# A change to a kernel

A Trainium2 kernel in raw Bass. Each change is traced through the code before it is run; then its result is given, and at the end why.

## The inputs

From the reference program:

~~~python
kernel_name = 'mk_gnn_preln_d1_gnn_r8_ca77dd'
_drawn_inputs = setup_inputs
def setup_inputs(seed: int=0):
    np.random.seed(seed)
    _w = jnp.asarray
    def _rec_inputs():
        import jax
        import jax.numpy as jnp
        _gk = jax.random.key(seed)
        x = -0.000202 + 1 * jax.random.normal(jax.random.fold_in(_gk, 1), (6250, 128), jnp.float32)
        src = jax.random.randint(jax.random.fold_in(_gk, 2), (200000,), 0, 6250, jnp.int32)
        dst = jnp.minimum((6250 * jax.random.uniform(jax.random.fold_in(_gk, 3), (200000,)) ** 2.0).astype(jnp.int32), 49999)
        _o = jnp.argsort(dst, stable=True)
        src = src[_o]
        dst = dst[_o]
        edge_attr_20 = jax.random.uniform(jax.random.fold_in(_gk, 11), (200000, 20), jnp.float32, 0.0, 1)
        edge_weight1 = jax.random.uniform(jax.random.fold_in(_gk, 13), (200000, 1), jnp.float32, 0.0, 1)
        return (x, src, dst, edge_attr_20, edge_weight1)
    x, src, dst, edge_attr_20, edge_weight1 = _rec_inputs()
    def _L0_gnn_setup():
        import jax, jax.numpy as jnp
        import numpy as np
        N_ATOMS = 6250
        N_PAIRS = 200000
        F = 128
        NF = 128
        RBF = 20
        LOG2 = float(np.log(2.0))
        def shifted_softplus(x):
            return jax.nn.softplus(x) - LOG2
        key = jax.random.key(seed)
        ks = jax.random.split(key, 12)
        inv = lambda n: 1.0 / np.sqrt(n)
        return {'atomic_embedding': jax.random.normal(ks[0], (N_ATOMS, F), jnp.float32), 'pair_indices': jax.random.randint(ks[1], (2, N_PAIRS), 0, N_ATOMS, jnp.int32), 'f_ij': jax.random.uniform(ks[2], (N_PAIRS, RBF), jnp.float32), 'f_ij_cutoff': jax.random.uniform(ks[3], (N_PAIRS, 1), jnp.float32), 'W_in': jax.random.normal(ks[4], (F, NF), jnp.float32) * inv(F), 'W_f1': jax.random.normal(ks[5], (RBF, NF), jnp.float32) * inv(RBF), 'b_f1': jnp.zeros((NF,), jnp.float32), 'W_f2': jax.random.normal(ks[6], (NF, NF), jnp.float32) * inv(NF), 'b_f2': jnp.zeros((NF,), jnp.float32), 'W_o1': jax.random.normal(ks[7], (NF, F), jnp.float32) * inv(NF), 'b_o1': jnp.zeros((F,), jnp.float32), 'W_o2': jax.random.normal(ks[8], (F, F), jnp.float32) * inv(F), 'b_o2': jnp.zeros((F,), jnp.float32)}
    _L0_gnn_all = _L0_gnn_setup()
    _L0_gnn_in = {k: v for k, v in _L0_gnn_all.items() if k in ('W_in', 'W_f1', 'b_f1', 'W_f2', 'b_f2', 'W_o1', 'b_o1', 'W_o2', 'b_o2')}
    del _L0_gnn_all
    return {'x': x, 'src': src, 'dst': dst, 'edge_attr_20': edge_attr_20, 'edge_weight1': edge_weight1, 'L0_gnn_W_in': _L0_gnn_in['W_in'], 'L0_gnn_W_f1': _L0_gnn_in['W_f1'], 'L0_gnn_b_f1': _L0_gnn_in['b_f1'], 'L0_gnn_W_f2': _L0_gnn_in['W_f2'], 'L0_gnn_b_f2': _L0_gnn_in['b_f2'], 'L0_gnn_W_o1': _L0_gnn_in['W_o1'], 'L0_gnn_b_o1': _L0_gnn_in['b_o1'], 'L0_gnn_W_o2': _L0_gnn_in['W_o2'], 'L0_gnn_b_o2': _L0_gnn_in['b_o2']}
def setup_inputs(seed=0):
    import zlib
    import numpy as np
    out = dict(_drawn_inputs(seed))
    spreads = {'L0_gnn_b_f1': (0.0, 0.1),
     'L0_gnn_b_f2': (0.0, 0.1),
     'L0_gnn_b_o1': (0.0, 0.1),
     'L0_gnn_b_o2': (0.0, 0.1)}
    factors = {}
    for name, (base, spread) in spreads.items():
        noise = np.random.default_rng([zlib.crc32(name.encode()), seed]).standard_normal(out[name].shape)
        drawn = base * np.exp(spread * noise) if base else spread * noise
        out[name] = jnp.asarray(drawn.astype(out[name].dtype))
    for name, factor in factors.items():
        out[name] = (out[name] * factor).astype(out[name].dtype)
    return out
~~~

## The kernel

This version passes the check below. Parts that the changes do not touch are left out, as marked.

~~~python
from contextlib import ExitStack
import math
import concourse.bass as bass
from concourse import mybir
P = 128
T = 4
CE = P * T
W = 42
KW = 3 * W
U = 16
ON_PE = (3, 7, 11, 15)
BINS = 16
CAP = 64
FIRST_PEELED = 2
SLOTS = 4
FW = P + 1
def gnn_kernel(nc, x, src, src_cols, dst, dst_cols, attr_cols, cutoff_cols, W_in, W_f1, b_f1, W_f2, b_f2, W_o1, b_o1, W_o2, b_o2, out):
    fp32, bf16, fp16, i32, i16 = (mybir.dt.float32, mybir.dt.bfloat16, mybir.dt.float16, mybir.dt.int32, mybir.dt.int16)
    ALU, ACT, AX = mybir.AluOpType, mybir.ActivationFunctionType, mybir.AxisListType
    N, F = x.shape
    NCH, HALVES, RBF, HALF = attr_cols.shape
    assert HALVES == 2 and HALF == CE // 2 and RBF <= 32 and F == P
    G = -(-NCH // P)
    rows_of = [min(P, NCH - g * P) for g in range(G)]
    NB = -(-N // P)
    NLAST = N - (NB - 1) * P
    NQ = -(-NB // 4)
    EB = 3
    NPC = -(-NB // EB)
    assert NLAST == P or (NB % 4 == 1 and NB % EB == 1)
    ACC_ROWS = -(-(N + P) // (10 * P)) * 10 * P
    LN2 = math.log(2.0)
    NU = NCH // U
    NPE = NU * len(ON_PE)
    NL = NB * P // BINS
    JT = BINS * CAP // P
    PC = 3 * F + 2
    NQU = len(ON_PE)
    assert NU >= FIRST_PEELED + 2 and NL <= 512 and NPE % 4 == 0 and NQU % SLOTS == 0 and JT == 2 * SLOTS and F == P
    acc = [nc.dram_tensor(f"acc{t}", (ACC_ROWS, F), fp32, kind="Internal").ap() for t in range(T)]
    xw_parts = nc.dram_tensor("xw_parts", (3, N, F), fp32, kind="Internal").ap()
    src_rows = nc.dram_tensor("src_rows", (NCH, CE), i16, kind="Internal").ap()
    dst_rows = nc.dram_tensor("dst_rows", (NCH, CE), bf16, kind="Internal").ap()
    ctx = ExitStack()
    with ctx:
        def sb(name, shape, dt=fp32):
            return ctx.enter_context(nc.sbuf_tensor(name, shape, dt))
        def sem(name):
            return ctx.enter_context(nc.semaphore(name))
        def high_half(words):
            return words.bitcast(bf16).rearrange("p (n two) -> p n two", two=2)[:, :, 1]
        ident = sb("ident", [P, P])
        ones = sb("ones", [P, P])
        ones_bf = sb("ones_bf", [P, P], bf16)
        column_no = sb("column_no", [P, P])
        row_no = sb("row_no", [P, 1])
        is_row = sb("is_row", [P, 3])
        weight = sb("weight", [P, 1])
        weight_limit = sb("weight_limit", [P, 1])
        weight_bits = sb("weight_bits", [P, 1], i32)
        later_bf = sb("later_bf", [P, P], bf16)
        counting = sb("counting", [P, BINS * CAP], fp16)
        spare_row = sb("spare_row", [P, 1])
        w_in = sb("w_in", [P, F])
        w_f1 = sb("w_f1", [64 + RBF, F])
        w_f2 = sb("w_f2", [P, F])
        w_o1 = sb("w_o1", [P, F])
        w_o2 = sb("w_o2", [P, F])
        bf1 = sb("bf1", [P, 1])
        bf1_negative = sb("bf1_negative", [P, 1])
        bf1_less_ln2 = sb("bf1_less_ln2", [P, P])
        bo1 = sb("bo1", [P, 1])
        bo1_negative = sb("bo1_negative", [P, 1])
        bo1_less_ln2 = sb("bo1_less_ln2", [P, P])
        bf2_row = sb("bf2_row", [P, F])
        bo2_row = sb("bo2_row", [P, F])
        bf2_hi = sb("bf2_hi", [P, F], bf16)
        bf2_mid = sb("bf2_mid", [P, F], bf16)
        bf2_rest = sb("bf2_rest", [P, F])
        bf2_sum = sb("bf2_sum", [P, F])
        bf2_parts = sb("bf2_parts", [P, T, F], bf16)
        stats = sb("stats", [P, NB, 6])
        meanvar = sb("meanvar", [P, NB, 2])
        std = sb("std", [P, NB])
        rstd = sb("rstd", [P, NB])
        region1 = sb("region1", [P, max(3 * G * CE, BINS * NL)])
        src_int = region1[:, 0:NCH * T].bitcast(i32).rearrange("p (c t) -> p c t", t=T)
        dst_f = region1[:, G * CE:2 * G * CE].rearrange("p (g e) -> p g e", g=G)
        accT = region1[:, 0:BINS * NL].rearrange("p (b l) -> p b l", b=BINS)
        pe_src, local_i, bit_i = (region1[:, 2 * G * CE + k * NPE * T:2 * G * CE + (k + 1) * NPE * T].bitcast(i32).rearrange("p (n t) -> p n t", t=T) for k in range(3))
        bin_f = region1[:, 2 * G * CE + 3 * NPE * T:2 * G * CE + 4 * NPE * T].rearrange("p (n t) -> p n t", t=T)
        assert 4 * NPE * T <= G * CE
        region2 = sb("region2", [P, max(NB * F, 4 * T * EB * F, 14 * CE + 6 * T)])
# ... lines 94 to 99 left out
        region3 = sb("region3", [P, max(2 * G * CE, T * BINS * CAP, T * NPE * BINS // 2)])
# ... lines 101 to 114 left out
        ZB = 10
        assert ACC_ROWS // P % ZB == 0
        NZ = ACC_ROWS // P // ZB
# ... lines 118 to 133 left out
        widest = sb("widest", [1, 2])
        narrow = sb("narrow", [1, 1])
        in_order = sb("in_order", [1, 1], i32)
        digits = sb("digits", [P, NPE, T, 2])
        rank = sb("rank", [P, T, NPE])
        place_col = sb("place_col", [P, NPE, T])
        rank_max = sb("rank_max", [P, 1])
        attrT = sb("attrT", [64 + RBF, 4, CE // 2])
        dst_b = sb("dst_b", [P, 4, CE], bf16)
        src_b = sb("src_b", [P, 4, CE], i16)
        xwin = sb("xwin", [P, 4, F])
        dst_now = sb("dst_now", [P, 4, T], i32)
        onehot = sb("onehot", [P, 2, CE], bf16)
        moved = sb("moved", [P, 4, T])
        target = sb("target", [P, 4, T], i32)
        ps_all = ctx.enter_context(nc.psum_tensor("ps", [P, 8, 512], fp32))
        ps = [ps_all[:, i, :] for i in range(8)]
        hidden_ps = ps_all[:, 4:6, 0:CE // 2]
        sums_ps = [ps[0][:, t * FW:(t + 1) * FW] for t in range(T - 1)] + [ps[5][:, CE // 2:CE // 2 + FW]]
        binned_ps = ps[1]
        s_xs = [sem(f"x_loaded{k}") for k in range(4)]
        s_w = sem("weights_loaded")
        s_chunks = [sem("src_loaded"), sem("dst_loaded")]
        s_cols = sem("src_columns_loaded")
        s_cut = sem("cutoff_columns_loaded")
        s_iota = sem("iota_done")
        s_const = sem("constants_ready")
        s_zero = sem("zeros_ready")
        s_accz = sem("accumulators_cleared")
        s_var = sem("variance_ready")
        s_std = sem("std_ready")
        s_chain = sem("dve_chain")
        s_norm = sem("normed_ready")
        s_tr = sem("hT_in_psum")
        s_hT = sem("hT_ready")
        s_xw = sem("xw_in_psum")
        s_part = [sem(f"xw_part{k}_ready") for k in range(3)]
        s_parts = [sem("xw_parts_stored_even"), sem("xw_parts_stored_odd")]
        s_shift = sem("bo1_less_ln2_ready")
        s_bias = sem("bias_sums_in_psum")
        s_biasr = sem("bias_rows_ready")
        s_src16 = sem("src_rows_16_ready")
        s_rel = sem("dst_rows_relative_ready")
        s_rows = sem("chunk_rows_stored")
        s_chf = sem("chunk_rows_float_ready")
        s_col = sem("columns_ready")
        s_diag = sem("diagonals_ready")
        s_bps = sem("bases_in_psum")
        s_base = sem("bases_ready")
        s_inbin = sem("bins_ready")
        s_rkps = sem("ranks_in_psum")
        s_rank = sem("ranks_ready")
        s_rmax = sem("rank_maxima_ready")
        s_rmps = sem("rank_maxima_in_psum")
        s_flag = sem("order_flag_ready")
        s_attr = [sem(f"attr_loaded{k}") for k in range(4)]
        s_dstb = [sem(f"dst_rows_loaded{k}") for k in range(4)]
        s_srcb = [sem(f"src_rows_loaded{k}") for k in range(4)]
        s_xwin = [sem(f"window_loaded{k}") for k in range(4)]
        s_dnow = [sem(f"dst_now_loaded{k}") for k in range(4)]
        s_gath = [sem(f"rows_gathered{k}") for k in range(4)]
        s_scat = [sem(f"scattered{t}") for t in range(T)]
        s_last_sum = sem("last_sums_ready")
        s_hp = sem("hidden_in_psum")
        s_size = sem("hidden_size_ready")
        s_exp = sem("hidden_exp_ready")
        s_log = sem("hidden_log_ready")
        s_h = sem("hidden_ready")
        s_oh = sem("onehot_ready")
        s_same = sem("same_ready")
        s_wcol = sem("message_weights_ready")
        s_last = sem("last_x_reloaded")
        s_go = sem("pool_may_go")
        s_sp_go = sem("sync_may_go")
        s_moved = sem("moved_ready")
        s_idx = sem("targets_ready")
        s_xgp = sem("xg_in_psum")
        s_xg = sem("xg_ready")
        s_fp = sem("filter_in_psum")
        s_msg = sem("message_ready")
        s_sp = sem("sums_in_psum")
        s_s = sem("sums_ready")
        s_place = sem("places_ready")
        s_mid = sem("payload_middle_ready")
        s_pay = sem("payload_ready")
        s_binps = sem("binned_in_psum")
        s_binned = sem("binned_ready")
        s_node = sem("in_node_ready")
        s_dense = sem("node_sums_in_psum")
        s_accT = sem("node_sums_added")
        s_accz_T = sem("node_sums_cleared")
        s_ald = [sem(f"acc_loaded{k}") for k in range(4)]
        s_add01 = sem("acc_0_1_added")
        s_add23 = sem("acc_2_3_added")
        s_add = sem("acc_added")
        s_tp = sem("totalT_in_psum")
        s_t = sem("totalT_ready")
        s_o1 = sem("out_hidden_in_psum")
        s_so = sem("out_size_ready")
        s_eo = sem("out_exp_ready")
        s_lo1 = sem("out_log_ready")
        s_o1s = sem("out_hidden_ready")
        s_o2 = sem("out_in_psum")
        s_o = sem("out_ready")
        s_ost = [sem("out_stored_even"), sem("out_stored_odd")]
        s_res = sem("residual_ready")
        def quad(q):
            b = range(4 * q, min(4 * q + 4, NB))
            return b, (NLAST if b[-1] == NB - 1 and NLAST < P else P)
        def piece(q):
            return range(EB * q, min(EB * q + EB, NB))
        def stores_until(q_end, h):
            return len(range(h, q_end, 2))
        x_pieces = [range(k * NB // 4, (k + 1) * NB // 4) for k in range(4)]
        quads_stored = [len(range(h, NQ, 2)) for h in range(2)]
        def halves(columns):
            return columns.rearrange("p (r c) -> p r c", r=2)
        def known(c):
            return type(c) is int
        def on_pe(u, k):
            return k % U in ON_PE and (not known(u) or 0 <= u * U + k < NU * U)
        def exists(u, k):
            return not known(u) or 0 <= u * U + k < NCH
        def pool_chunk(u, k):
            return exists(u, k) and not on_pe(u, k)
        def pe_until(u, k):
            if known(u):
                return sum(1 for c in range(min(u * U + k + 1, NU * U)) if c % U in ON_PE)
            q, r = divmod(k, U)
            return (u + q) * len(ON_PE) + sum(1 for n in ON_PE if n <= r)
        def pool_until(u, k):
            if known(u):
                return max(0, min(u * U + k + 1, NCH)) - pe_until(u, k)
            q, r = divmod(k, U)
            return (u + q) * (U - len(ON_PE)) + (r + 1 - sum(1 for n in ON_PE if n <= r))
        def wait(eng, semaphore, value):
            if CUR[0] and value <= 0:
                raise RuntimeError("NONPOSITIVE " + str(value))
            if not known(value) or value > 0:
                eng.wait_ge(semaphore, value)
        def after(eng, semaphore, u, k):
            wait(eng, semaphore, u * U + k + 1)
        def after_slot(eng, semaphores, u, k, dmas=1):
            if not known(u) or u * U + k >= 0:
                wait(eng, semaphores[k % 4], (u * (U // 4) + k // 4 + 1) * 16 * dmas)
        def src_rows_until(u, k):
            if known(u):
                return sum(1 for c in range(k % 4, u * U + k + 1, 4) if c % U not in ON_PE or c >= NU * U)
            q, r = divmod(k, U)
            ours = [n for n in range(k % 4, U, 4) if n not in ON_PE]
            return (u + q) * len(ours) + sum(1 for n in ours if n <= r)
        BINNED_AT = {4: (0,), 5: (1, 2), 6: (3, 4), 7: (5, 6), 8: (7,)}
        NODES_AT = ((5, 0, (3, 2)), (6, 0, (1, 0)), (7, 1, (3, 2)), (8, 1, (1, 0)))
        DENSE_AT = ((7, 0), (9, 1))
        ADDED_AT = ((8, 0), (10, 1))
        LAST_DENSE = NU * U - U + ON_PE[-1] + DENSE_AT[-1][0]
        EXTRA = 2 * (SLOTS - 1)
        def tile_of(kk_slot, i):
            return (2 * kk_slot + i) % JT
        def binnings(u, k):
            jobs = []
            for off in sorted(BINNED_AT, reverse=True):
                if (k - off) % U in ON_PE and on_pe(u, k - off):
                    jobs += [(pe_until(u, k - off) - 1, ON_PE.index((k - off) % U) % SLOTS, i) for i in BINNED_AT[off]]
            return jobs
        def dense_jobs(u, k, table, lag):
            jobs = []
            for off, i, *more in sorted(table, reverse=True):
                if (k - off) % U in ON_PE and on_pe(u, k - off):
                    jobs.append((pe_until(u, k - off) - 1, ON_PE.index((k - off) % U) % SLOTS, i, *more))
            if known(u):
                e = u * U + k - LAST_DENSE - 1 - lag
                if 0 <= e < EXTRA:
                    jobs.append((NPE + e // 2, e // 2, e % 2, *[(3, 2, 1, 0) for _ in table[0][2:]]))
            return jobs
        def holds(kk, d):
            return not known(kk) or 0 <= kk - d < NPE
        def nodes_until(kk, i):
            if known(kk):
                return sum(sum(1 for d in range(SLOTS) if holds(q, d)) * (2 if q < kk else i + 1) for q in range(kk + 1))
            return kk * (2 * SLOTS) + SLOTS * (i + 1) - SLOTS * (SLOTS - 1)
        def hybrid_steps(eng, step):
            for k in (-2, -1):
                step(0, k)
            for u in range(FIRST_PEELED):
                for k in range(U):
                    step(u, k)
            CUR[0] = 1
            for k in range(U):
                step(FIRST_PEELED, k)
            CUR[0] = 0
            for turn in range(1, NU - FIRST_PEELED - 1):
                for k in range(U):
                    step(turn + FIRST_PEELED, k)
            for c in range((NU - 1) * U, max(NCH + 2, LAST_DENSE + EXTRA + 3)):
                step(c // U, c % U)
        def general_steps(eng, step):
            turns = (NCH - 2 - 6) // 4
            for i in range(-2, 6):
                step(i, i % 4)
            with eng.Fori(0, turns) as turn:
                for j in range(4):
                    step(turn * 4 + (6 + j), (6 + j) % 4)
            for i in range(6 + turns * 4, NCH + 2):
                step(i, i % 4)
        def there(c):
            return not known(c) or 0 <= c < NCH
        def past(eng, semaphore, c, per=1):
            if not known(c) or c >= 0:
                eng.wait_ge(semaphore, c * per + per)
        def past_slot(eng, semaphores, c, slot, dmas=1):
            if not known(c) or c >= 0:
                eng.wait_ge(semaphores[slot], (c - slot) * (4 * dmas) + 16 * dmas)
        def both(eng, value_of, hybrid, general):
            eng.wait_ge(s_flag, 1)
            flag = value_of()
            with eng.If(flag == 1):
                hybrid()
            with eng.Else():
                general()
        CUR = [0]
        block = ctx.enter_context(nc.Block())
        @block.sync
        def _(sp):
            def load_nodes(k):
                b = x_pieces[k]
                whole = b if b[-1] < NB - 1 or NLAST == P else b[:-1]
                sp.dma_start(xs[:, whole[0]:whole[-1] + 1, :],
                             x[whole[0] * P:(whole[-1] + 1) * P, :].rearrange("(b p) f -> p b f", p=P)).then_inc(s_xs[k], 16)
                if len(whole) < len(b):
                    sp.dma_start(xs[0:NLAST, NB - 1, :], x[(NB - 1) * P:N, :]).then_inc(s_xs[k], 16)
            def load_chunks(k):
                tile = chunk_i[:, k]
                for g in range(G):
                    r = rows_of[g]
                    sp.dma_start(tile[0:r, g, :], (src, dst)[k][g * P:g * P + r, :]).then_inc(s_chunks[k], 16)
# ... lines 370 to 379 left out
            def clear(t, k):
                sp.dma_start(acc[t].rearrange("(k p r) f -> k p (r f)", p=P, r=ZB)[k], zeros).then_inc(s_accz, 16)
# ... lines 382 to 384 left out
            def store_rows(semaphore, a, tile):
                for g in range(G):
                    sp.wait_ge(semaphore, g + 1)
                    sp.dma_start(a[g * P:g * P + rows_of[g], :], tile[0:rows_of[g], g, :]).then_inc(s_rows, 16)
# ... lines 389 to 408 left out
            def after_parts():
                for h in range(2):
                    sp.wait_ge(s_parts[h], 16 * 3 * quads_stored[h])
            def load_attr(c, slot):
                for r in range(2):
                    sp.dma_start(attrT[64 * r:64 * r + RBF, slot, :],
                                 attr_cols[bass.ds(c, 1), r, :, :].rearrange("o k e -> k (o e)")).then_inc(s_attr[slot], 16)
            def reload_nodes():
                whole = NB if NLAST == P else NB - 1
                sp.dma_start(xs[:, 0:whole, :], x[0:whole * P, :].rearrange("(b p) f -> p b f", p=P)).then_inc(s_last, 16)
                if NLAST < P:
                    sp.dma_start(xs[0:NLAST, NB - 1, :], x[(NB - 1) * P:N, :]).then_inc(s_last, 16)
            def hybrid_loads():
                def step(u, k):
                    n, slot = k + 2, (k + 2) % 4
                    if exists(u, n):
                        c = u * U + n
                        after(sp, s_hp, u, n - 4)
                        sp.sem_inc(s_sp_go, 1)
                        load_attr(c, slot)
                        after(sp, s_oh, u, n - 4)
                        sp.sem_inc(s_sp_go, 1)
                        sp.dma_start(dst_b[:, slot, :], dst_rows[bass.ds(c, 1), :].to_broadcast([P, CE])).then_inc(s_dstb[slot], 16)
                    if pool_chunk(u, n):
                        wait(sp, s_same, pool_until(u, n - 4))
                        sp.sem_inc(s_sp_go, 1)
                        sp.dma_start(src_b[:, slot, :], src_rows[bass.ds(u * U + n, 1), :].to_broadcast([P, CE])).then_inc(s_srcb[slot], 16)
                    n, slot = k + 1, (k + 1) % 4
                    if exists(u, n):
                        base = sp.value_load(base_row[0:1, bass.ds(u * U + n, 1)], min_val=0, max_val=N - W)
                        after(sp, s_xgp, u, n - 4)
                        sp.sem_inc(s_sp_go, 1)
                        if known(u) and u * U + n == 0:
                            after_parts()
                        sp.dma_start(xwin[0:KW, slot, :], xw_parts[:, bass.ds(base, W), :]).then_inc(s_xwin[slot], 16)
# ... lines 444 to 450 left out
                def step(i, m):
                    c, slot = i + 2, (m + 2) % 4
                    if there(c):
                        past(sp, s_hp, c - 4)
                        sp.sem_inc(s_sp_go, 1)
                        load_attr(c, slot)
                        past(sp, s_same, c - 4)
                        sp.sem_inc(s_sp_go, 1)
                        sp.dma_start(src_b[:, slot, :], src_rows[bass.ds(c, 1), :].to_broadcast([P, CE])).then_inc(s_srcb[slot], 16)
                        past_slot(sp, s_gath, c - 4, slot, T)
                        sp.sem_inc(s_sp_go, 1)
                        sp.dma_start(dst_now[:, slot, :], dst_cols[:, bass.ds(c, 1), :].rearrange("p o t -> p (o t)")).then_inc(s_dnow[slot], 16)
# ... lines 463 to 494 left out
            def scatter(t, slot):
                pool.sem_inc(s_go, 1)
                nc.gpsimd.indirect_dma_start(
                    out=acc[t], out_offset=bass.IndirectOffsetOnAxis(ap=target[:, slot, t:t + 1], axis=0),
                    in_=summed[:, slot, t, 0:F], in_offset=None,
                    compute_op=ALU.add).then_inc(s_scat[t], 16)
            def hybrid_scatters():
                def step(u, k):
                    n = k - 1
                    if pool_chunk(u, n):
                        wait(pool, s_idx, pool_until(u, n))
                        wait(pool, s_s, pool_until(u, n))
                        for t in range(T):
                            wait(pool, s_scat[t], 16 * (pool_until(u, n) - 1))
                            scatter(t, n % 4)
# ... lines 510 to 513 left out
                def step(i, m):
                    c, slot = i + 1, (m + 1) % 4
                    if there(c):
                        past(pool, s_xg, c - 4)
                        past_slot(pool, s_dnow, c, slot)
                        pool.sem_inc(s_go, 1)
                        for t in range(T):
                            nc.gpsimd.indirect_dma_start(
                                out=gathered[:, slot, t, :], out_offset=None, in_=xw_parts[0],
                                in_offset=bass.IndirectOffsetOnAxis(ap=dst_now[:, slot, t:t + 1], axis=0)).then_inc(s_gath[slot], 16)
                    c, slot = i - 1, (m - 1) % 4
                    if there(c):
                        past(pool, s_idx, c)
                        past(pool, s_s, c)
                        for t in range(T):
                            past(pool, s_scat[t], c - 1, 16)
                            scatter(t, slot)
# ... lines 531 to 560 left out
            def relu(q):
                blocks, last = quad(q)
                w = (len(blocks) - 1) * P + last
                act.wait_ge(s_tr, q + 1)
                if q >= 2:
                    act.wait_ge(s_xw, q - 1)
                nc.scalar.activation(hT[:, q % 2, 0:w], ps[q % 2][:, 0:w], ACT.Relu).then_inc(s_hT, 1)
# ... lines 568 to 581 left out
            def softplus(z, bias, a, steps, value):
                nc.scalar.activation(a, z, ACT.Abs, bias=bias).then_inc(steps[0], 1)
                act.wait_ge(steps[0], value)
                nc.scalar.activation(a, a, ACT.Exp, scale=-1.0).then_inc(steps[1], 1)
                act.wait_ge(steps[1], value)
                nc.scalar.activation(a, a, ACT.Ln, bias=1.0).then_inc(steps[2], 1)
            def take_sums(slot):
                nc.scalar.activation(summed[:, slot, T - 1, :], sums_ps[T - 1], ACT.Copy).then_inc(s_last_sum, 1)
                nc.scalar.activation(summed[:, slot, 0:T - 1, :].rearrange("p t c -> p (t c)"), ps[0][:, 0:(T - 1) * FW], ACT.Copy).then_inc(s_s, 1)
# ... lines 591 to 598 left out
                def step(u, k):
                    jobs = binnings(u, k)
                    n = k + 1
                    if exists(u, n):
                        after(act, s_hp, u, n)
                        after(act, s_h, u, n - 2)
                        softplus(hidden_ps, bf1[:, 0:1], halves(hidden_exp[:, n % 2, :]), (s_size, s_exp, s_log), u * U + n + 1)
                    for job in jobs[:1]:
                        take_binned(*job)
                    n = k
                    if exists(u, n):
                        after(act, s_xgp, u, n)
                        after(act, s_msg, u, n - 2)
                        for t in range(T):
                            last = nc.scalar.activation(xg[:, n % 2, t * F:(t + 1) * F], ps[3][:, t * F:(t + 1) * F], ACT.Copy,
                                                        scale=cut_col[:, bass.ds(u * U + n, 1), t])
                        last.then_inc(s_xg, 1)
                    for job in jobs[1:]:
                        take_binned(*job)
                    n = k - 1
                    if pool_chunk(u, n):
                        wait(act, s_sp, pool_until(u, n))
                        for t in range(T):
                            wait(act, s_scat[t], 16 * pool_until(u, n - 4))
                        wait(act, s_moved, pool_until(u, n - 4))
                        take_sums(n % 4)
                hybrid_steps(act, step)
            def general_evacuations():
                def step(i, m):
                    c, odd = i + 1, (m + 1) % 2
                    if there(c):
                        past(act, s_hp, c)
                        past(act, s_h, c - 2)
                        softplus(hidden_ps, bf1[:, 0:1], halves(hidden_exp[:, odd, :]), (s_size, s_exp, s_log), c + 1)
                    c, slot, odd = i, m, m % 2
                    if there(c):
                        past_slot(act, s_gath, c, slot, T)
                        past(act, s_msg, c - 2)
                        for t in range(T):
                            last = nc.scalar.activation(xg[:, odd, t * F:(t + 1) * F], gathered[:, slot, t, :], ACT.Copy,
                                                        scale=cut_col[:, bass.ds(c, 1), t])
                        last.then_inc(s_xg, 1)
                    c, slot = i - 1, (m - 1) % 4
                    if there(c):
                        past(act, s_sp, c)
                        for t in range(T):
                            past(act, s_scat[t], c - 4, 16)
                        past(act, s_moved, c - 4)
                        take_sums(slot)
# ... lines 648 to 664 left out
        def _(dve):
            chain = [0]
            def link(ins):
                chain[0] += 1
                ins.then_inc(s_chain, 1)
                dve.wait_ge(s_chain, chain[0])
            V = nc.vector
            V.memset(ones[:, :], 1.0)
            V.memset(ones_bf[:, :], 1.0)
            dve.wait_ge(s_iota, 3)
            V.tensor_scalar(ident[:, :], column_no[:, :], row_no[:, 0:1], None, ALU.is_equal)
            link(V.tensor_scalar(weight_bits[:, :], row_no[:, 0:1], -1.0, 127.0 + 63.0, ALU.mult, ALU.add))
            link(V.tensor_scalar(weight[:, :].bitcast(i32), weight_bits[:, :], 23, None, ALU.logical_shift_left))
# ... lines 678 to 683 left out
            for k in range(3):
                V.tensor_scalar(is_row[:, k:k + 1], row_no[:, 0:1], float(k), None, ALU.is_equal)
            V.tensor_scalar(spare_row[:, :], row_no[:, 0:1], float(N), None, ALU.add).then_inc(s_const, 1)
            dve.wait_ge(s_const, 1)
# ... lines 688 to 719 left out
            def normalize(q):
                for b in quad(q)[0]:
                    r = P if b < NB - 1 else NLAST
                    last = V.tensor_scalar(normed[0:r, b, :], xs[0:r, b, :], meanvar[0:r, b, 0:1], rstd[0:r, b:b + 1],
                                           ALU.subtract, ALU.mult)
                last.then_inc(s_norm, 1)
# ... lines 726 to 758 left out
            def bases():
                dve.wait_ge(s_bps, 1)
                V.tensor_copy(base_row[0:1, 0:NCH], ps[6][0:1, 0:NCH]).then_inc(s_base, 1)
                link(V.tensor_reduce(widest[0:1, 0:1], ps[7][0:1, 0:NCH], AX.X, ALU.max))
            def bins():
                dve.wait_ge(s_cols, 16)
                dve.wait_ge(s_src16, G)
                dve.wait_ge(s_iota, 3)
                for r, k in enumerate(ON_PE):
                    last = V.tensor_copy(pe_src[:, :, :].rearrange("p (u r) t -> p u r t", r=len(ON_PE))[:, :, r, :],
                                         src_int[:, 0:NU * U, :].rearrange("p (u k) t -> p u k t", k=U)[:, :, k, :])
                link(last)
                V.tensor_scalar(local_i[:, :, :], pe_src[:, :, :], 4, None, ALU.logical_shift_right)
                link(V.tensor_scalar(pe_src[:, :, :], pe_src[:, :, :], BINS - 1, None, ALU.bitwise_and))
                V.tensor_scalar(bit_i[:, :, :], local_i[:, :, :], 1, None, ALU.bitwise_and)
                link(V.tensor_copy(bin_f[:, :, :], pe_src[:, :, :]))
                V.tensor_copy(digits[:, :, :, 1], bit_i[:, :, :])
                V.tensor_tensor(digits[:, :, :, 0], local_i[:, :, :], bit_i[:, :, :], ALU.subtract)
                for t in range(T):
                    V.tensor_tensor(in_bin[:, t, :, :], bin_f[:, :, t].unsqueeze(2).to_broadcast([P, NPE, BINS]),
                                    counting[:, 0:BINS].unsqueeze(1).to_broadcast([P, NPE, BINS]), ALU.is_equal).then_inc(s_inbin, 1)
            def ranks(j):
                t, h = divmod(j, 2)
                half = slice(h * (NPE // 2), (h + 1) * (NPE // 2))
                n = NPE // 4
                counts = ps_all[:, 4:6, 0:n * BINS].rearrange("p s (n b) -> p s n b", b=BINS)
                own = in_bin[:, t, half, :].rearrange("p (s n) b -> p s n b", s=2)
                dve.wait_ge(s_rkps, j + 1)
                for s in range(2):
                    last = V.tensor_tensor(counts[:, s], counts[:, s], own[:, s], ALU.mult)
                link(last)
                V.tensor_reduce(rank[:, t, half].rearrange("p (s n) -> p s n", s=2), counts, AX.X, ALU.add).then_inc(s_rank, 1)
            def flag():
                dve.wait_ge(s_rank, 2 * T)
                V.scalar_tensor_tensor(place_col[:, :, :].rearrange("p n t -> p t n"), bin_f[:, :, :].rearrange("p n t -> p t n"), float(CAP),
                                       rank[:, :, :], ALU.mult, ALU.add)
                V.tensor_reduce(rank_max[:, :], rank[:, :, :].rearrange("p t n -> p (t n)"), AX.X, ALU.max).then_inc(s_rmax, 1)
                dve.wait_ge(s_rmps, 1)
                link(V.tensor_reduce(widest[0:1, 1:2], ps[7][0:1, 0:P], AX.X, ALU.max))
                link(V.tensor_scalar(narrow[0:1, 0:1], widest[0:1, 0:1], float(W), None, ALU.is_lt))
                V.scalar_tensor_tensor(in_order[0:1, 0:1], widest[0:1, 1:2], float(CAP), narrow[0:1, 0:1],
                                       ALU.is_lt, ALU.mult).then_inc(s_flag, 1)
            normalize(0)
            normalize(1)
            for q in range(NQ + 2):
                if q >= 2:
                    less_high(q - 2, 1)
                if q + 2 < NQ:
                    normalize(q + 2)
                if q == 2:
                    extremes(range(0, (G + 1) // 2))
                if q == 3:
                    extremes(range((G + 1) // 2, G))
                if q == 4:
                    diagonals()
                if q == 8:
                    bases()
                if 1 <= q <= NQ:
                    less_high(q - 1, 0)
            bins()
            for j in range(2 * T):
                ranks(j)
            flag()
            dve.wait_ge(s_col, 1)
            dve.wait_ge(s_tr, NQ)
            V.tensor_copy(message[:, :, :, F:FW].rearrange("p h t o -> p (h t) o"),
                          weight[:, 0:1].unsqueeze(1).to_broadcast([P, 2 * T, 1])).then_inc(s_wcol, 1)
            def duplicates(c, slot, same_half):
                V.tensor_tensor(same_half.rearrange("p (t e) -> p t e", t=T),
                                src_b[:, slot, :].rearrange("p (t e) -> p t e", t=T),
                                src_col[:, bass.ds(c, 1), :].rearrange("p o t -> p (o t)").unsqueeze(2).to_broadcast([P, T, P]),
                                ALU.is_equal).then_inc(s_same, 1)
            def move(slot):
                V.tensor_scalar(moved[:, slot, :], summed[:, slot, :, F], weight_limit[:, 0:1], spare_row[:, 0:1], ALU.is_gt, ALU.mult).then_inc(s_moved, 1)
            def aim(c, slot):
                V.tensor_tensor(target[:, slot, :], moved[:, slot, :], src_col[:, bass.ds(c, 1), :].rearrange("p o t -> p (o t)"),
                                ALU.max).then_inc(s_idx, 1)
            def combine(odd):
                V.scalar_tensor_tensor(halves(hidden[:, odd, :]), hidden_ps, bf1_negative[:, 0:1], halves(hidden_exp[:, odd, :]),
                                       ALU.max, ALU.add).then_inc(s_h, 1)
            def hybrid_work():
                def places(u, n, tiles):
                    kk = pe_until(u, n) - 1
                    h = ON_PE.index(n % U) % 2
                    if tiles[0] == 0:
                        wait(dve, s_binps, (kk - 1) * JT)
                    for t in tiles:
                        V.tensor_scalar(place[:, h, t, :], counting[:, :], place_col[:, bass.ds(kk, 1), t], None,
                                        ALU.is_equal).then_inc(s_place, 1)
                def step(u, k):
                    n = k - 2
                    if pool_chunk(u, n):
                        wait(dve, s_s, pool_until(u, n))
                        move(n % 4)
                        wait(dve, s_moved, pool_until(u, n))
                        for t in range(T):
                            wait(dve, s_scat[t], 16 * pool_until(u, n - 4))
                        aim(u * U + n, n % 4)
                    n = k + 1
                    if exists(u, n):
                        after_slot(dve, s_dstb, u, n)
                        after(dve, s_xgp, u, n - 2)
                        V.tensor_scalar(onehot[0:KW, n % 2, :], dst_b[0:KW, n % 4, :], row_in_window[0:KW, 0:1], None,
                                        ALU.is_equal).then_inc(s_oh, 1)
                        after(dve, s_log, u, n)
                        after(dve, s_fp, u, n - 1 - 1)
                        combine(n % 2)
                    for kk, h, i in dense_jobs(u, k, ADDED_AT, 1):
                        j = tile_of(h, i)
                        wait(dve, s_dense, kk * 2 + i + 1)
                        into = accT[:, 2 * j:2 * j + 2, :]
                        if known(kk) and kk < SLOTS:
                            V.tensor_copy(into, ps_all[:, 6:8, 0:NL]).then_inc(s_accT, 1)
                        else:
                            wait(dve, s_accT, (kk - SLOTS) * 2 + i + 1)
                            V.tensor_tensor(into, into, ps_all[:, 6:8, 0:NL], ALU.add).then_inc(s_accT, 1)
                    n = k
                    if pool_chunk(u, n):
                        wait(dve, s_srcb[n % 4], 16 * src_rows_until(u, n))
                        wait(dve, s_sp, pool_until(u, n - 2))
                        duplicates(u * U + n, n % 4, same[:, n % 2, :])
                    if exists(u, n):
                        after(dve, s_fp, u, n)
                        after(dve, s_xg, u, n)
                        filtered = ps[2].rearrange("p (t f) -> p t f", t=T)
                        gate = xg[:, n % 2, :].rearrange("p (t f) -> p t f", t=T)
                        if on_pe(u, n):
                            kk = pe_until(u, n) - 1
                            wait(dve, s_binps, (kk - 1) * JT)
                            V.tensor_tensor(payload[:, ON_PE.index(n % U) % 2, :, 0:F], filtered, gate, ALU.mult).then_inc(s_msg, 1)
                            places(u, n, (0, 1))
                        else:
                            V.tensor_tensor(message[:, n % 2, :, 0:F], filtered, gate, ALU.mult).then_inc(s_msg, 1)
                    n = k - 1
                    if on_pe(u, n):
                        kk = pe_until(u, n) - 1
                        h = ON_PE.index(n % U) % 2
                        whole, middle, low = (payload[:, h, :, i * F:(i + 1) * F] for i in range(3))
                        def top(i):
                            return payload_high[:, h, :, i * F:(i + 1) * F]
                        after(dve, s_msg, u, n)
                        V.tensor_copy(payload[:, h, :, 3 * F:PC], digits[:, bass.ds(kk, 1), :, :].rearrange("p o t d -> p (o t) d"))
                        V.tensor_tensor(middle, whole, top(0), ALU.subtract).then_inc(s_mid, 1)
                        wait(dve, s_mid, kk + 1)
                        V.tensor_tensor(low, middle, top(1), ALU.subtract).then_inc(s_pay, 1)
                    if on_pe(u, k - 2):
                        places(u, k - 2, (2,))
                    if on_pe(u, k - 3):
                        places(u, k - 3, (3,))
                    for kk, h, i, ages in dense_jobs(u, k, NODES_AT, 0):
                        j = tile_of(h, i)
                        wait(dve, s_dense, kk * 2 + i - 1)
                        for d in ages:
                            if holds(kk, d):
                                slot = (h - d) % SLOTS
                                wait(dve, s_binned, (kk - d) * JT + i + 2 * d + 1)
                                V.tensor_scalar(in_node[:, i, slot, :], counting[:, 0:NL], binned[:, slot, j, 3 * F:3 * F + 1],
                                                binned[:, slot, j, 3 * F + 1:PC], ALU.subtract, ALU.is_equal).then_inc(s_node, 1)
                hybrid_steps(dve, step)
                dve.wait_ge(s_accT, 2 * NPE + EXTRA)
            def general_work():
                V.memset(accT, 0.0).then_inc(s_accz_T, 1)
                dve.wait_ge(s_accz_T, 1)
                def step(i, m):
                    c, slot = i - 2, (m - 2) % 4
                    if there(c):
                        past(dve, s_s, c)
                        move(slot)
                        past(dve, s_moved, c)
                        for t in range(T):
                            past(dve, s_scat[t], c - 4, 16)
                        aim(c, slot)
                    c, odd = i + 1, (m + 1) % 2
                    if there(c):
                        past(dve, s_log, c)
                        past(dve, s_fp, c - 2)
                        combine(odd)
                    c, slot, odd = i, m, m % 2
                    if there(c):
                        past_slot(dve, s_srcb, c, slot)
                        past(dve, s_sp, c - 2)
                        duplicates(c, slot, same[:, odd, :])
                        past(dve, s_fp, c)
                        past(dve, s_xg, c)
                        V.tensor_tensor(message[:, odd, :, 0:F], ps[2].rearrange("p (t f) -> p t f", t=T),
                                        xg[:, odd, :].rearrange("p (t f) -> p t f", t=T), ALU.mult).then_inc(s_msg, 1)
# ... lines 945 to 971 left out
            def out_hidden(q):
                n, h = len(piece(q)) * P, q % 2
                dve.wait_ge(s_lo1, q + 1)
                if q >= 2:
                    dve.wait_ge(s_o2, q - 1)
                V.scalar_tensor_tensor(hid_o[:, h, 0:n], ps[4 + h][:, 0:n], bo1_negative[:, 0:1], log_o[:, h, 0:n], ALU.max, ALU.add).then_inc(s_o1s, 1)
# ... lines 978 to 989 left out
                    with_pe_part(q - 1)
                if 2 <= q < NPC + 2:
                    out_hidden(q - 2)
                if q >= 3:
                    finish(q - 3)
        @block.tensor
        def _(pe):
            MM, TR = nc.tensor.matmul, nc.tensor.transpose
            pe.wait_ge(s_const, 1)
            def tr(q):
                blocks, last = quad(q)
                pe.wait_ge(s_norm, q + 1)
                if q >= 2:
                    pe.wait_ge(s_hT, q - 1)
                for j, b in enumerate(blocks):
                    r = last if j == len(blocks) - 1 else P
                    ins = TR(ps[q % 2][:, j * P:j * P + r], normed[0:r, b, :], ident[0:r, 0:r])
                ins.then_inc(s_tr, 1)
            def product(q):
                blocks, last = quad(q)
                pe.wait_ge(s_hT, q + 1)
                if q >= 2:
                    pe.wait_ge(s_part[0], q - 1)
                for j, b in enumerate(blocks):
                    r = last if j == len(blocks) - 1 else P
                    ins = MM(ps[2 + q % 2][0:r, j * F:(j + 1) * F], hT[:, q % 2, j * P:j * P + r], w_in[:, :], start=True, stop=True)
                ins.then_inc(s_xw, 1)
            def bases():
                pe.wait_ge(s_diag, 1)
                pe.wait_ge(s_biasr, 1)
                for k in range(2):
                    for g in range(G):
                        r = rows_of[g]
                        ins = MM(ps[6 + k][:, g * P:g * P + r], ones[0:r, :], diag[0:r, g, k, 0:r], start=True, stop=True)
                ins.then_inc(s_bps, 1)
            def ranks(j):
                t, h = divmod(j, 2)
                n = NPE // 4
                pe.wait_ge(s_inbin, t + 1)
                wait(pe, s_rank, j)
                for s in range(2):
                    first = h * (NPE // 2) + s * n
                    for b in range(t + 1):
                        ins = MM(ps[4 + s][:, 0:n * BINS], ones_bf[:, :] if b < t else later_bf[:, :],
                                 in_bin[:, b, first:first + n, :].rearrange("p n b -> p (n b)"), start=(b == 0), stop=(b == t))
                ins.then_inc(s_rkps, 1)
            pe.wait_ge(s_w, 16 * 10)
            pe.wait_ge(s_shift, 1)
            MM(ps[6][:, 0:F], bf1_less_ln2[:, :], w_f2[:, :], start=True, stop=True)
            MM(ps[6][:, F:2 * F], bo1_less_ln2[:, :], w_o2[:, :], start=True, stop=True).then_inc(s_bias, 1)
            for q in range(NQ + 1):
                if q < NQ:
                    tr(q)
                if q >= 1:
                    product(q - 1)
                    if q == 7:
                        bases()
            for j in range(2 * T):
                ranks(j)
            pe.wait_ge(s_rmax, 1)
            TR(ps[7][0:1, 0:P], rank_max[:, 0:1], ident[:, :]).then_inc(s_rmps, 1)
            def hidden_product(slot):
                for r in range(2):
                    rows = slice(64 * r, 64 * r + RBF)
                    ins = MM(hidden_ps[:, r, :], w_f1[rows, :], attrT[rows, slot, :], start=True, stop=True)
                ins.then_inc(s_hp, 1)
            def filter_product(odd):
                MM(ps[2], ones_bf[:, :], bf2_parts[:, :, :].rearrange("p t f -> p (t f)"), start=True, stop=False, skip_group_check=True)
                for t in range(T):
                    ins = MM(ps[2][:, t * F:(t + 1) * F], hidden[:, odd, t * P:(t + 1) * P], w_f2[:, :],
                             start=False, stop=(t == T - 1), skip_group_check=True)
                ins.then_inc(s_fp, 1)
            def same_product(odd, tiles):
                for t in tiles:
                    ins = MM(sums_ps[t], same[:, odd, t * P:(t + 1) * P], message[:, odd, t, :], start=True, stop=True)
                return ins
            payload_high = payload.rearrange("p h t c -> p (h t c)").bitcast(bf16).rearrange(
                "p (h t c two) -> p h t c two", h=2, t=T, two=2)[:, :, :, :, 1]
            def bin_up(kk, h, i):
                j = tile_of(h, i)
                if i == 0:
                    wait(pe, s_pay, kk + 1)
                    wait(pe, s_place, T * (kk + 1))
                wait(pe, s_binned, kk * JT + i)
                for t in range(T):
                    ins = MM(binned_ps[:, 0:PC], place[:, h % 2, t, j * P:(j + 1) * P], payload_high[:, h % 2, t, :],
                             start=(t == 0), stop=(t == T - 1))
                ins.then_inc(s_binps, 1)
            def add_nodes(kk, h, i):
                j = tile_of(h, i)
                wait(pe, s_node, nodes_until(kk, i))
                wait(pe, s_accT, kk * 2 + i)
                ages = [d for d in (3, 2, 1, 0) if holds(kk, d)]
                for d in ages:
                    slot = (h - d) % SLOTS
                    for part in range(3):
                        for r in range(2):
                            rows = slice(r * CAP, (r + 1) * CAP)
                            ins = MM(ps[6 + r][:, 0:NL], binned[rows, slot, j, part * F:(part + 1) * F], in_node[rows, i, slot, :],
                                     start=(d == ages[0] and part == 0), stop=(d == ages[-1] and part == 2))
                ins.then_inc(s_dense, 1)
            def hybrid_products():
                def step(u, k):
                    jobs = binnings(u, k)
                    for job in jobs[:1]:
                        bin_up(*job)
                    n = k + 1
                    if exists(u, n):
                        after_slot(pe, s_attr, u, n, 2)
                        after(pe, s_h, u, n - 1)
                        wait(pe, s_last_sum, pool_until(u, n - 3))
                        hidden_product(n % 4)
                    n = k
                    if exists(u, n):
                        after(pe, s_oh, u, n)
                        after_slot(pe, s_xwin, u, n)
                        after(pe, s_xg, u, n - 1)
                        for t in range(T):
                            ins = MM(ps[3][:, t * F:(t + 1) * F], onehot[0:KW, n % 2, t * P:(t + 1) * P],
                                     high_half(xwin[0:KW, n % 4, :]), start=True, stop=True)
                        ins.then_inc(s_xgp, 1)
                        after(pe, s_h, u, n)
                        after(pe, s_msg, u, n - 1)
                        filter_product(n % 2)
                    for job in dense_jobs(u, k, DENSE_AT, 0):
                        add_nodes(*job)
                    for job in jobs[1:]:
                        bin_up(*job)
                    n = k - 1
                    if pool_chunk(u, n):
                        wait(pe, s_same, pool_until(u, n))
                        after(pe, s_msg, u, n)
                        wait(pe, s_s, pool_until(u, n) - 1)
                        same_product(n % 2, range(T - 1))
                        if exists(u, n + 2):
                            after(pe, s_h, u, n + 2)
                        same_product(n % 2, (T - 1,)).then_inc(s_sp, 1)
                hybrid_steps(pe, step)
            def general_products():
                def step(i, m):
                    c, slot = i + 1, (m + 1) % 4
                    if there(c):
                        past_slot(pe, s_attr, c, slot, 2)
                        past(pe, s_h, c - 1)
                        past(pe, s_last_sum, c - 3)
                        hidden_product(slot)
                    c, odd = i, m % 2
                    if there(c):
                        past(pe, s_h, c)
                        past(pe, s_msg, c - 1)
                        filter_product(odd)
                    c, odd = i - 1, (m - 1) % 2
                    if there(c):
                        past(pe, s_same, c)
                        past(pe, s_msg, c)
                        past(pe, s_s, c - 1)
                        same_product(odd, range(T - 1))
                        if there(c + 2):
                            past(pe, s_h, c + 2)
                        same_product(odd, (T - 1,)).then_inc(s_sp, 1)
                general_steps(pe, step)
            pe.wait_ge(s_wcol, 1)
            both(pe, lambda: pe.value_load(in_order[0:1, 0:1], min_val=0, max_val=1), hybrid_products, general_products)
            for q in range(NPC + 2):
                if q < NPC:
# ... lines 1155 to 1176 left out
_WEIGHTS = ['L0_gnn_W_in', 'L0_gnn_W_f1', 'L0_gnn_b_f1', 'L0_gnn_W_f2', 'L0_gnn_b_f2', 'L0_gnn_W_o1', 'L0_gnn_b_o1',
            'L0_gnn_W_o2', 'L0_gnn_b_o2']
def kernel(**inputs):
# ... lines 1180 to 1188 left out
    def rows(a, mode):
        return _np.pad(a.reshape(edges), (0, spare), mode=mode).reshape(chunks, CE)
    def columns(a):
        return a.reshape(chunks, T, P).transpose(2, 0, 1)
# ... lines 1193 to 1206 left out
    for name, a in laid.items():
        a = _np.ascontiguousarray(a)
        arrays[f"in_{name}_dram"] = a
        args.append(nc.dram_tensor(f"in_{name}_dram", a.shape, _mybir.dt.from_np(a.dtype), kind="ExternalInput").ap())
    shape = arrays["in_x_dram"].shape
    args.append(nc.dram_tensor("out_dram", shape, _mybir.dt.float32, kind="ExternalOutput").ap())
# ... lines 1213 to 1216 left out
~~~

## The check

Each version is built for the chip and then run in the instruction-level simulator with its race detector on. The run must end, and the outputs must be finite and agree with the reference within bounds. A version can fail by a data race, a semaphore race, a deadlock, NaN or inf, wrong values, a read of memory that it has not written, or a refusal by the build. The simulator fills memory that was never written with NaN and refuses most reads of bytes that still belong to an earlier tile.

## Change 1, to the kernel above

~~~diff
--- before.py
+++ after.py
@@ -7,8 +7,8 @@
 CE = P * T
 W = 42
 KW = 3 * W
-U = 16
-ON_PE = (3, 7, 11, 15)
+U = 28
+ON_PE = (3, 6, 10, 13, 17, 20, 24, 27)
 BINS = 16
 CAP = 64
 FIRST_PEELED = 2
@@ -213,7 +213,7 @@
         s_msg = sem("message_ready")
         s_sp = sem("sums_in_psum")
         s_s = sem("sums_ready")
-        s_place = sem("places_ready")
+        s_place = [sem("places_ready_even"), sem("places_ready_odd")]
         s_mid = sem("payload_middle_ready")
         s_pay = sem("payload_ready")
         s_binps = sem("binned_in_psum")
@@ -282,7 +282,7 @@
             q, r = divmod(k, U)
             ours = [n for n in range(k % 4, U, 4) if n not in ON_PE]
             return (u + q) * len(ours) + sum(1 for n in ours if n <= r)
-        BINNED_AT = {4: (0,), 5: (1, 2), 6: (3, 4), 7: (5, 6), 8: (7,)}
+        BINNED_AT = {4: (0, 1, 2), 5: (3, 4, 5), 6: (6, 7)}
         NODES_AT = ((5, 0, (3, 2)), (6, 0, (1, 0)), (7, 1, (3, 2)), (8, 1, (1, 0)))
         DENSE_AT = ((7, 0), (9, 1))
         ADDED_AT = ((8, 0), (10, 1))
@@ -844,7 +844,7 @@
                         wait(dve, s_binps, (kk - 1) * JT)
                     for t in tiles:
                         V.tensor_scalar(place[:, h, t, :], counting[:, :], place_col[:, bass.ds(kk, 1), t], None,
-                                        ALU.is_equal).then_inc(s_place, 1)
+                                        ALU.is_equal).then_inc(s_place[h], 2)
                 def step(u, k):
                     n = k - 2
                     if pool_chunk(u, n):
@@ -1069,7 +1069,7 @@
                 j = tile_of(h, i)
                 if i == 0:
                     wait(pe, s_pay, kk + 1)
-                    wait(pe, s_place, T * (kk + 1))
+                    wait(pe, s_place[h % 2], T * (kk - h % 2 + 2))
                 wait(pe, s_binned, kk * JT + i)
                 for t in range(T):
                     ins = MM(binned_ps[:, 0:PC], place[:, h % 2, t, j * P:(j + 1) * P], payload_high[:, h % 2, t, :],
~~~

### Trace

1. Hunks, in order.
   - `U` goes 16 to 28 and `ON_PE` from 4 to 8 entries. This touches `NU`, `NPE`, `NQU`, `digits`, `rank`, `place_col`, `in_bin`, the region1 views and every chunk count.
   - `s_place` becomes two semaphores.
   - `BINNED_AT` packs the eight bin products into offsets 4, 5, 6 (bank 1, `s_binps`, `s_binned`).
   - `places` increments `s_place[h]` by 2.
   - `bin_up` waits `s_place[h % 2]` at `T * (kk - h % 2 + 2)`.

2. Sizes. 200000 edges in chunks of 512 give NCH = 391 and G = 4. `NU` = 13, `NPE` = 104, `NQU` = 8. The asserts hold: 13 >= 4, 104 % 4 = 0, 8 % 4 = 0. `4 * NPE * T` = 1664 <= 2048. `bin_f` ends at word 4096 + 1664 = 5760 of 6272. Region3 needs 3328 words for `in_bin`, below 4096. `ranks` has n = 26, so 26 * 16 = 416 columns, inside a 512-column bank. Named tensors grow by 256 + 128 + 128 = 512 bytes per partition; the full total cannot be formed.

3. Slots. 28 is a multiple of 4, so `k % 4` and `U // 4` = 7 in `after_slot` stay consistent. `src_rows_until` steps by 4 and skips PE chunks. kk = 8u + index, so `index % SLOTS` = kk % 4 and `index % 2` = kk % 2. In `bins`, r runs 0..7 over `(u r)` with r = 8, filling all 104 entries before `link(last)`.

4. Can place increments arrive out of order? PE chunks stand at 3, 6, 10, 13, ..., 27, 31: gaps of 3 and 4. At DVE step 6, kk = 1 writes tiles 0 and 1, then `places(u, k - 3, (3,))` writes kk = 0 tile 3. One shared counter would mix them. With the split, kk = 0 needs 4*(0+2) = 8 = 4 tiles x 2; kk = 1 needs 4*(1-1+2) = 8; kk = 2 and 3 need 16; kk = 103 needs 4*104 = 416 = 52*8. Each count matches one parity, and kk = 2 starts at step 10, after kk = 0's last tile at step 6.

5. Is an increment of 2 legal? The Trainium skill's overview gives compute semaphores an increment of 1, against 16 for DMA. It states no refusal of another amount on a compute instruction. The arithmetic is exact; the builder's acceptance remains a residual risk.

6. Buffer reuse. `places` and the payload write wait `s_binps >= (kk-1)*JT`, so every product of kk-2 is complete. For a chunk at n with kk-2 at n-7, those end in PE step n-1, before DVE step n needs them. `payload` and `place` for that parity are free.

7. New bin order. For n: 0,1,2 at n+4; 3,4,5 at n+5; 6,7 at n+6. The next chunk starts no earlier than n+7, so no two chunks share a step. PE waits `s_binned >= kk*JT + i` before reusing bank 1. At n+4, ACT takes 0 after the softplus and 1 after the xg copies; PE has already issued `hidden_product` and xgp, so product 2 can proceed. `take_binned` is left out; its own waits are not visible.

8. Does the binned ring still have room? Take (kk,7) overwrites the tile last used by `add_nodes(kk-1,1)`. With gap 3 that job runs at PE step n-3+9 = n+6, before `jobs[1:]`, which holds bin 7. Its nodes come from DVE step n+5, and `s_accT` from the addition at n-3+8 = n+5. The order is feasible.

9. Node overlap. With gap 3, step a+8 holds offset 8 of kk and offset 5 of kk+1. Reverse sorting puts kk first, so `nodes_until` counts in order. The new `in_node` half waits `s_dense >= 2(kk+1)-1`, which is `add_nodes(kk,0)` at a+7. Dense steps a+7, a+9, a+10 and additions a+8, a+10, a+11 never cross.

10. Tail. The last PE chunk is 363 and `LAST_DENSE` = 336+27+9 = 372. Extras run at steps 373..378, now among live chunks. At 373 PE issues hidden, xgp and filter before `add_nodes(104,0)`, and DVE 373 needs those plus sums of 371. No cycle appears. Additions total 2*107 = 214 = 2*104+6. The final step 392 covers them, and 27 tail chunks take the pool path.

11. Startup. At `FIRST_PEELED` = 2, kk is at least about 14, so no wait is nonpositive while `CUR[0]` is set. Turns give u = 3..11, then c from 336; no chunk is skipped. Pool scatters fall to 287 per t.

12. Forecast: no ordering or count fault follows. The riskiest new access is PE's read of `place` with interleaved parities, closed by `wait(pe, s_place[h % 2], T * (kk - h % 2 + 2))`. Remaining doubt lies in the increment of 2 and the unprinted `take_binned`. A pass is expected.

Verdict before the run: it passes the check (chance of passing: 83 in 100).

### Result

The version passed the check.

## Why change 1 passed

A near version failed with a data race:

~~~text
RaceCondition: Single-core race (core 0)
READ(region3) without proper synchronization with prior op WRITE(region3) which is DVE instruction #320, but this READ is only synchronized with DVE instructions through #318.
Prior Instruction I-28113 : DVE TensorScalarPtr out=[dt.bfloat16@region3_set+3072:[[8192, 128], [1, 1024]]] in=[dt.float16@counting_set:[[1024, 128], [1, 1024]], dt.float32@place_col_set+3:[[512, 128], [4, 1]]] op0=AluOpType.is_equal reverse0=False op1=AluOpType.bypass reverse1=False apply_transpose=False is_tensor_scalar_addr=False is_scalar_tensor_tensor=False is_tensor_tensor_scan=False negate_second_output=False  update:S[places_ready]++1
[cut]
~~~

From that version to this one:

~~~diff
--- before.py
+++ after.py
@@ -8,6 +8,6 @@
 W = 42
 KW = 3 * W
-U = 12
-ON_PE = (2, 5, 8, 11)
+U = 28
+ON_PE = (3, 6, 10, 13, 17, 20, 24, 27)
 BINS = 16
 CAP = 64
@@ -214,5 +214,5 @@
         s_sp = sem("sums_in_psum")
         s_s = sem("sums_ready")
-        s_place = sem("places_ready")
+        s_place = [sem("places_ready_even"), sem("places_ready_odd")]
         s_mid = sem("payload_middle_ready")
         s_pay = sem("payload_ready")
@@ -283,5 +283,5 @@
             ours = [n for n in range(k % 4, U, 4) if n not in ON_PE]
             return (u + q) * len(ours) + sum(1 for n in ours if n <= r)
-        BINNED_AT = {4: (0,), 5: (1, 2), 6: (3, 4), 7: (5, 6), 8: (7,)}
+        BINNED_AT = {4: (0, 1, 2), 5: (3, 4, 5), 6: (6, 7)}
         NODES_AT = ((5, 0, (3, 2)), (6, 0, (1, 0)), (7, 1, (3, 2)), (8, 1, (1, 0)))
         DENSE_AT = ((7, 0), (9, 1))
@@ -845,5 +845,5 @@
                     for t in tiles:
                         V.tensor_scalar(place[:, h, t, :], counting[:, :], place_col[:, bass.ds(kk, 1), t], None,
-                                        ALU.is_equal).then_inc(s_place, 1)
+                                        ALU.is_equal).then_inc(s_place[h], 2)
                 def step(u, k):
                     n = k - 2
@@ -1070,5 +1070,5 @@
                 if i == 0:
                     wait(pe, s_pay, kk + 1)
-                    wait(pe, s_place, T * (kk + 1))
+                    wait(pe, s_place[h % 2], T * (kk - h % 2 + 2))
                 wait(pe, s_binned, kk * JT + i)
                 for t in range(T):
~~~

The easiest break is PE reading `place` too early. DVE writes tiles 0 and 1 at step n, tile 2 at n+2 and tile 3 at n+3. Where PE chunks stand three apart, the next chunk's tiles 0 and 1 come at n+3, before `places(u, k - 3, (3,))`.

The near version's `ON_PE = (2, 5, 8, 11)` has that gap, one `s_place` and `T * (kk + 1)`. For kk = 0 the fourth increment comes from kk = 1 tile 0, so a wait for 4 passes two instructions early. The message fits: the write is `place_col_set+3` into `region3_set+3072`, tile 3 of kk = 0. It is #320, with order known only through #318. The reader is likely the first `bin_up` product.

Here `wait(pe, s_place[h % 2], T * (kk - h % 2 + 2))` counts one parity only. Chunks of one parity are seven steps apart, so all four tiles of kk precede those of kk+2. With increments of 2, kk = 0 and kk = 1 each wait for 8. The deciding rule comes from the code and the message: a counted wait covers a write only if increments issued before that write cannot fill the count.

`BINNED_AT` closes another risk: with the old table and gap 3, `bin_up(kk+1, 0)` would precede `bin_up(kk, 7)` on PE and wait for its take for ever. The near version has that table and that gap too, but its printed message reports only the race, so this hang rests on the code alone.

On a chip. No chip run of this version is shown, and a pass in the simulator leaves that open.

The trace in hindsight. The forecast was right. Step 4 decided it: it asked whether increments from two chunks mix, found kk = 1 tiles 0 and 1 ahead of kk = 0 tile 3 at step 6, and recounted 8, 8, 16, 16 and 416 correctly.

Step 11 is false in a bound: "kk is at least about 14". At u = 2, k = 0, offset 8 reaches chunk 48, local 20, which is kk = 13. Its waits remain positive, so the conclusion stands.

Step 7 rightly keeps two chunks' bins out of one step, but did not say that the old table would hang at gap 3.

Steps 7 and 12 left `take_binned` open, and step 2 left the space total open. The pass settles both for build and simulator. It also settles step 5: the increment of 2 was accepted.

To carry over. When the spacing of software-pipelined chunks shrinks, list in issue order every increment of each shared counter and check that the count waited for cannot be filled by the next chunk's early pieces. Do the same for single-bank rings whose jobs from two chunks may now share a step.
